# Graph network with on-chip edge sort, complex filters and feed-forward block

A Trainium2 kernel in raw Bass, and a series of changes to it. Each change is traced through the code, then its result is given.

The vector engine packs each edge into one fp32 key, `ends_int[0] * KEY_BASE + ends_int[1]`, on 128 partitions of 1024 elements, and sorts the 2^17 keys in 153 compare-exchange stages that alternate between `keys[0]` and `keys[1]`. A first sort carries keys only and yields neighbour and node lists; a second one, spread over chunks by `sort_between`, also carries the edge weights in `loads`. Three edge passes work in 51 rounds of 4 slots: the tensor engine turns gathered rows, the vector engine scans them, the tensor engine turns them back, and the scalar engine evacuates and stores them. Dense layers run as jobs over PSUM banks, ordered by `a_ready` with `a_taken` and `v_ready` with `v_taken`. Dependent vector instructions are ordered by `step`, which increments `dve_step` and waits for the new count.

## The inputs

The reference program's inputs, by name, type and shape:

~~~text
x: float32 [3125, 128]
src: int32 [103125]
dst: int32 [103125]
edge_weight: float32 [103125]
L0_gnn_W1r: float32 [128, 128]
L0_gnn_W1i: float32 [128, 128]
L0_gnn_b1r: float32 [128]
L0_gnn_b1i: float32 [128]
L0_gnn_t1r: float32 []
L0_gnn_t1i: float32 []
L0_gnn_eb1r: float32 [128]
L0_gnn_eb1i: float32 [128]
L0_gnn_W2r: float32 [128, 128]
L0_gnn_W2i: float32 [128, 128]
L0_gnn_b2r: float32 [128]
L0_gnn_b2i: float32 [128]
L0_gnn_t2r: float32 []
L0_gnn_t2i: float32 []
L0_gnn_eb2r: float32 [128]
L0_gnn_eb2i: float32 [128]
L1_gnn_W: float32 [128, 128]
L1_gnn_b: float32 [128]
L1_gnn_gamma: float32 [128]
L1_gnn_beta: float32 [128]
L2_gnn_W_in_w: float32 [128, 128]
L2_gnn_W_in_b: float32 [128]
L2_gnn_W_upd_w: float32 [256, 128]
L2_gnn_W_upd_b: float32 [128]
L2_gnn_W_out_w: float32 [128, 128]
L2_gnn_W_out_b: float32 [128]
L2_gnn_ln1_g: float32 [128]
L2_gnn_ln1_b: float32 [128]
L2_gnn_ln2_g: float32 [128]
L2_gnn_ln2_b: float32 [128]
L2_gnn_ffn1_w: float32 [128, 512]
L2_gnn_ffn1_b: float32 [512]
L2_gnn_ffn2_w: float32 [512, 128]
L2_gnn_ffn2_b: float32 [128]
L3_gnn_W: float32 [128, 128]
~~~

## The kernel

This version passes the check below. Parts that the changes do not touch are left out, as marked.

~~~python
from contextlib import ExitStack
import concourse.bass as bass
from concourse import mybir
ALU = mybir.AluOpType
ACT = mybir.ActivationFunctionType
F32 = mybir.dt.float32
I32 = mybir.dt.int32
U8 = mybir.dt.uint8
BF16 = mybir.dt.bfloat16
AX_X = mybir.AxisListType.X
P = 128
N = 3125
E = 103125
T = -(-N // P)
NP = T * P
TAIL = N - (T - 1) * P
GW = [512] * (NP // 512) + ([NP % 512] if NP % 512 else [])
G = len(GW)
EP, EF = 125, 825
SF = 1024
SORT_BITS = 17
KEY_BASE = 4096.0
PAD_KEY = 4096.0 * 4096.0 - 1.0
LEAVES = 2 * E // N
PAIRS = LEAVES // 2
SB = 32
CR = 3
CE = CR * PAIRS
CT = CR * T
PACK = 6
RC = 450
RG = -(-N // RC)
RS = RC // (CR * PACK)
CHUNKS0 = RG * RS * PACK
MT, MP = 10, CHUNKS0 // 10
OH = 5
CBANKS = 4
SLOTS = 4
ROUNDS = -(-E // (512 * SLOTS))
CHUNKS = ROUNDS * SLOTS
FFN = 512
NEG = -3.0e38
TWO_PI_HI = 6.28125
TWO_PI_LO = 6.283185307179586 - 6.28125
PI = 3.141592653589793
EPS = 1e-5
STAGES = [(k, s) for k in range(1, SORT_BITS + 1) for s in range(k - 1, -1, -1)]
LAST = len(STAGES) % 2
WORK = [3 if s >= 10 else 2 for _, s in STAGES]
BETWEEN = [[j for j in range(len(STAGES)) if sum(WORK[:j]) * 2 * CHUNKS // sum(WORK) == c] for c in range(2 * CHUNKS)]
NVEC = 23
ARG, SIN, TMP, MAG = 0, 4, 8, 12
B_, ABSB, SGN, POSB, NEGB, EX2, EX4, CH, SH, W0R, W0I, W1R, W1I = range(16, 42, 2)
assert EP * EF == E and LAST == 1
assert RC % (CR * PACK) == 0 and RS == T and RS % OH == 0 and RG % 2 == 1 and MT * MP == CHUNKS0 and MP <= P
assert PACK * CT <= 512 and CHUNKS0 * CE <= P * SF and RG * RC <= NP
assert 2 * E % N == 0 and LEAVES % 2 == 0 and N <= KEY_BASE
def gnn_kernel(nc, x, src, dst, edge_weight, W1r, W1i, b1r, b1i, t1r, t1i, eb1r, eb1i,
               W2r, W2i, b2r, b2i, t2r, t2i, eb2r, eb2i, L1_W, L1_b, gamma, beta,
               W_in, b_in, W_upd, b_upd, W_out, b_out, ln1_g, ln1_b, ln2_g, ln2_b,
               ffn1_w, ffn1_b, ffn2_w, ffn2_b, L3_W, out):
    with ExitStack() as ctx:
        def sb(name, shape, dt=F32):
            return ctx.enter_context(nc.sbuf_tensor(name, shape, dt))
        def sem(name):
            return ctx.enter_context(nc.semaphore(name))
        def dram(name, shape, dt=F32):
            return nc.dram_tensor(name, shape, dt, kind="Internal").ap()
# ... lines 69 to 77 left out
        tables = [dram(f"table_{i}", [NP, P]) for i in range(3)]
        scans = [dram(f"scan_{i}", [CHUNKS * 512, P]) for i in range(3)]
        ident = sb("ident", [P, P])
        ones = sb("ones", [P, P])
        iota_bf = sb("iota_bf", [P, P], BF16)
        gate_word = sb("gate_word", [P, SLOTS])
        node_no = sb("node_no", [P, T])
        node_last = sb("node_last", [P, 1])
        first_cols = sb("first_cols", [P, P])
        firsts = sb("firsts", [P, SF // SB])
        search = sb("search", [P, 5, T])
        search_int = sb("search_int", [P, 2, T], I32)
        looked_up = sb("looked_up", [P, T, SB])
        carry_row = sb("carry_row", [1, 1 + P])
        carry_parts = sb("carry_parts", [1, 2 * P])
        carry = sb("carry", [P, 1])
        iota_f = sb("iota_f", [P, P])
        pint = sb("pint", [P, 8], I32)
        bit_sign = sb("bit_sign", [P, 8])
        pair_sign = sb("pair_sign", [P, 8])
        wmat = {k: sb(f"w_{k}", [P, P]) for k in ("1r", "1i", "2r", "2i", "l1", "in", "out", "l3")}
        w_upd = sb("w_upd", [P, 2, P])
        w_ffn1 = sb("w_ffn1", [P, FFN])
        w_ffn2 = sb("w_ffn2", [P, FFN // P, P])
        wt = {k: sb(f"wt_{k}", [P, P]) for k in ("1r", "1i", "2r", "2i", "l1")}
        wt2i_neg = sb("wt2i_neg", [P, P])
        cols = sb("cols", [P, 16])
        COL = {k: i for i, k in enumerate(("b1r", "b1i", "eb1r", "eb1i", "b2r", "b2i", "eb2r", "b_in", "b_upd",
                                           "f0", "f1", "f2", "f3"))}
        vrow = sb("vrow", [1, 4, P])
        VROW = {k: i for i, k in enumerate(("l1_b", "b_in", "b_out", "f2b"))}
        vb = sb("vb", [P, 6, P])
        VB = {k: i for i, k in enumerate(("gamma", "beta", "ln1_g", "ln1_b", "ln2_g", "ln2_b"))}
        tv = sb("tv", [P, 4])
        sc = sb("sc", [P, 64])
        sci = sb("sci", [P, 4], I32)
        coef = [sb(f"coef{l}", [P, 7, P]) for l in range(2)]
        X = sb("X", [P, T, P])
# ... lines 116 to 123 left out
        areas = [sort_memory[:, i * SF:(i + 1) * SF] for i in range(6)]
        keys, loads = areas[0:2], areas[2:4]
        other_key, other_load = areas[4:6]
        ends_int = [a[0:EP, 0:EF].bitcast(I32) for a in areas[4:6]]
        above = sb("above", [P, SF], U8)
        ends = sb("ends", [P, T], I32)
        nv = sb("nv", [P, 8, T])
        NONEMPTY, DIS, DINV, WSUM = 3, 4, 5, 6
# ... lines 132 to 135 left out
        def flat(t):
            return t[:, :, :].rearrange("p a b -> p (a b)")
# ... lines 138 to 149 left out
        diag = T4[:, 0:SLOTS * 512].rearrange("p (s j f) -> p s j f", s=SLOTS, j=4)
        key_int = loads[0].bitcast(I32)
        nbr_int = loads[1].bitcast(I32)
        node_f = other_key
        restart_f = keys[1 - LAST]
        keep_f = loads[0]
        MW = MT * CE
        chunk_nbr, chunk_low, chunk_high = (shared[:, i * MW:(i + 1) * MW].bitcast(I32) for i in range(3))
        chunk_low_f, chunk_code_f = (T4[:, i * MW:(i + 1) * MW] for i in range(2))
        low_turned = keys[LAST].bitcast(BF16)[:, 0:CHUNKS0]
        code_turned = other_load.bitcast(BF16)[:, 0:CHUNKS0]
        oh_memory = sort_memory[:, 2 * SF:5 * SF].bitcast(BF16)
        PL, PC = PACK * P, PACK * CT
# ... lines 163 to 165 left out
        bank = [ctx.enter_context(nc.psum_tensor(f"bank{i}", [P, 512], F32)) for i in range(8)]
        ABANKS, VBANKS = 4, 3
# ... lines 168 to 180 left out
        AJ = {k: i for i, k in enumerate(ajobs)}
        VJ = {k: i for i, k in enumerate(vjobs)}
        def tiles(g):
            return range(4 * g, 4 * g + GW[g] // P)
        def gcols(g):
            return slice(512 * g, 512 * g + GW[g])
        def grows(buf, g):
            return buf[:, 4 * g:4 * g + GW[g] // P, :]
        loaded = {k: sem(f"loaded_{k}") for k in ("edges", "x", "weights", "vectors", "t")}
        x_zeroed = sem("x_zeroed")
        gated = [sem(f"gated{s}") for s in range(SLOTS)]
        const_step = sem("const_step")
        consts_ready = sem("consts_ready")
# ... lines 194 to 197 left out
        v_ready, v_taken = sem("v_ready"), sem("v_taken")
        dve_step = sem("dve_step")
        firsts_ready, firsts_stored = sem("firsts_ready"), sem("firsts_stored")
        looking, landed = sem("looking"), sem("landed")
# ... lines 202 to 238 left out
        def _(sp):
# ... lines 240 to 282 left out
            def load_group(g):
                sp.wait_ge(group_stored[g % 2], 16 * len(range(g % 2, RG, 2)))
                sp.wait_ge(sums_ready, RG + g - 1 if g else RG)
                sp.dma_start(count_cols[g % 2].rearrange("p t r -> p (t r)"), count_dram[g]).then_inc(group_loaded[g % 2], 16)
            for g in range(2):
# ... lines 288 to 290 left out
            for c, ends_of in enumerate((src, dst)):
                sp.dma_start(ends_int[c], ends_of.rearrange("(p f) -> p f", f=EF)).then_inc(loaded["edges"], 16)
            sp.dma_start(loads[0][0:EP, 0:EF], edge_weight.rearrange("(p f) -> p f", f=EF)).then_inc(loaded["edges"], 16)
            sp.wait_ge(ends_found, 1)
            sp.dma_start(ends_dram[0:1].rearrange("(o f) -> o f", o=1), node_last[0:1, :]).then_inc(ends_stored, 16)
# ... lines 296 to 302 left out
            def chunk_lists(i0, starts, weighted):
                by_chunk = m_dram[0:CHUNKS * 512].rearrange("(c p j) -> c p j", p=P, j=4)
                w_by_chunk = w_dram[0:CHUNKS * 512].rearrange("(c p j) -> c p j", p=P, j=4)
                starts_by_chunk = starts.rearrange("(c e) -> c e", e=512)
                with sp.Fori(i0 * ROUNDS, i0 * ROUNDS + ROUNDS) as i:
# ... lines 308 to 319 left out
            def store_table(i0):
                for g in range(G):
                    a = 4 * g
                    b = a + GW[g] // P
                    sp.wait_ge(table_ready, i0 * G + g + 1)
                    sp.dma_start(tables[i0][a * P:b * P, :].rearrange("(t p) f -> p t f", p=P), grows(R2, g))\
                        .then_inc(table_stored[i0], 16)
# ... lines 327 to 331 left out
            sp.wait_ge(list_ready, 4)
            sp.dma_start(w_dram.rearrange("(p f) -> p f", f=SF), loads[LAST]).then_inc(weights_stored, 16)
            sp.dma_start(other_key, keep_sum.rearrange("(p f) -> p f", f=SF)).then_inc(keep_loaded, 16)
            sp.wait_ge(wsum_ready, 1)
            sp.dma_start(wsum_dram.rearrange("(p f) o -> p (f o)", f=SF), keys[0]).then_inc(wsum_stored, 16)
            store_table(2)
            sp.wait_ge(weights_stored, 16)
            chunk_lists(2, keep_sum, True)
            sp.wait_ge(x_next, 4)
            sp.dma_start(out[0:(T - 1) * P, :].rearrange("(t p) f -> p t f", p=P), X[:, 0:T - 1, :]).then_inc(out_stored, 16)
            sp.dma_start(out[(T - 1) * P:N, :], X[0:TAIL, T - 1, :]).then_inc(out_stored, 16)
            sp.wait_ge(out_stored, 32)
        @block.gpsimd
        def _(pool):
            def gate(slot, count):
                pool.nop().then_inc(gated[slot], 1)
            pool.memset(ident[:, :], 0.0).then_inc(const_step, 1)
            pool.memset(ones[:, :], 1.0).then_inc(const_step, 1)
            pool.memset(node_last[:, :], -1.0).then_inc(const_step, 1)
            pool.memset(carry_row[:, :], 0.0).then_inc(const_step, 1)
            pool.iota(node_no[:, :], pattern=[[P, T]], base=0, channel_multiplier=1,
                      allow_small_or_imprecise_dtypes=True).then_inc(const_step, 1)
            pool.memset(T4[:, RG * RC:NP], 0.0).then_inc(const_step, 1)
            pool.memset(X[:, T - 1, :], 0.0).then_inc(x_zeroed, 1)
            pool.iota(pint[:, 0:1], pattern=[[0, 1]], base=0, channel_multiplier=1).then_inc(const_step, 1)
            pool.iota(iota_f[:, :], pattern=[[1, P]], base=0, channel_multiplier=0,
                      allow_small_or_imprecise_dtypes=True).then_inc(const_step, 1)
            pool.wait_ge(const_step, 8)
            pool.affine_select(out=ident[:, :], in_=ident[:, :], compare_op=ALU.not_equal, fill=1.0, base=0,
                               pattern=[[-1, P]], channel_multiplier=1).then_inc(const_step, 1)
            pool.wait_ge(const_step, 9)
            pool.tensor_copy(iota_bf[:, :], iota_f[:, :]).then_inc(consts_ready, 1)
            done = [0]
            def split(ins):
                done[0] += 1
                ins.then_inc(split_step, 1)
                pool.wait_ge(split_step, done[0])
            for j in range(-(-T // 2)):
                a, b = 2 * j, min(2 * j + 2, T)
                whole = stage_pair[:, a:b, :]
                high, mid, low = (part[:, a:b, :] for part in split_pair)
# ... lines 373 to 411 left out
        def _(pe):
            def a_bank(job):
                n = AJ[job]
                if n >= ABANKS:
                    pe.wait_ge(a_taken, n - ABANKS + 1)
                return bank[n % ABANKS]
            def v_bank(job):
                n = VJ[job]
                if n >= VBANKS:
                    pe.wait_ge(v_taken, n - VBANKS + 1)
                return bank[4 + n % VBANKS]
            def turn_tiles(name, source, a_bank_or_v, ready, wait_for=None):
                for g in range(G):
                    if wait_for:
                        pe.wait_ge(a_taken, AJ[wait_for, g] + 1)
                    b = a_bank_or_v((name, g))
                    for t in tiles(g):
                        mm = pe.transpose(b[:, (t % 4) * P:(t % 4 + 1) * P], source(t), ident[:, :])
                    mm.then_inc(ready, 1)
            def x_tile(t):
                return X[:, t, :]
            def cols_of(buf, t):
                return buf[:, t * P:(t + 1) * P]
            def rows_jobs(name, columns, weight, bias, wait_for):
                for g in range(G):
                    pe.wait_ge(a_taken, AJ[wait_for, g] + 1)
                    b = v_bank((name, g))
                    for t in tiles(g):
                        o = b[:, (t % 4) * P:(t % 4 + 1) * P]
                        mm = pe.matmul(o, cols_of(columns, t), weight, start=True, stop=bias is None)
                        if bias is not None:
                            mm = pe.matmul(o, ones[0:1, :], vrow[0:1, VROW[bias], :], start=False, stop=True)
                    mm.then_inc(v_ready, 1)
            pe.wait_ge(consts_ready, 1)
# ... lines 446 to 458 left out
            for j in range(-(-T // 2)):
                b = a_bank(("pair", j))
                for t in range(2 * j, min(2 * j + 2, T)):
                    o = b[:, (t % 2) * 256:(t % 2) * 256 + 256]
                    pe.matmul(o, cols_of(T2, t), coef[0][:, 0:2, :].rearrange("p a f -> p (a f)"), start=True, stop=False)
# ... lines 464 to 469 left out
            for name, source in (("low", chunk_low_f), ("code", chunk_code_f)):
                for j in range(-(-MT // 4)):
                    b = a_bank((name, j))
                    for t in range(4 * j, min(4 * j + 4, MT)):
                        mm = pe.transpose(b[0:CE, (t % 4) * MP:(t % 4 + 1) * MP], source[0:MP, t * CE:(t + 1) * CE],
                                          ident[0:MP, 0:MP])
                    mm.then_inc(a_ready, 1)
            pe.wait_ge(a_taken, AJ["code", -(-MT // 4) - 1] + 1)
            def build(g, i, first=False):
                pe.wait_ge(pack_ready[i % OH], g * (RS // OH * 2) + (i // OH * 2 + 2))
                held = i - CBANKS if i >= CBANKS else max(x for x in range(RS) if x % CBANKS == i) - RS
                if not first or held >= 0:
                    pe.wait_ge(built_taken, g * RS + (held + 1))
                for c in range(PACK):
                    mm = pe.matmul(bank[4 + i % CBANKS][:, c * CT:(c + 1) * CT], pack_lo[i % OH][0:CE, c, :],
                                   pack_hi[i % OH][0:CE, c, :], start=True, stop=True)
                mm.then_inc(built, 1)
            def own_rows(layer, g, hr, hi, free):
                w0r, w0i, w0i_neg = (coef[layer][:, c, :] for c in (4, 5, 6))
                own = bass.ds(g * RC, RC)
                par = bank_pair[0]
                if free is not None:
                    pe.wait_ge(z_taken, free)
                pe.matmul(bank[2 * par][:, 0:RC], w0r, hr[:, own], start=True, stop=False)
                pe.matmul(bank[2 * par][:, 0:RC], w0i_neg, hi[:, own], start=False, stop=False)
                if layer == 0:
                    pe.matmul(bank[2 * par + 1][:, 0:RC], w0i, hr[:, own], start=True, stop=False)
                    pe.matmul(bank[2 * par + 1][:, 0:RC], w0r, hi[:, own], start=False, stop=False)
            def neighbours(layer, t):
                par = bank_pair[0]
                for part in range(3):
                    end = t == T - 1 and part == 2
                    if layer == 0:
                        for c in range(2):
                            mm = pe.matmul(bank[2 * par + c][:, 0:RC], split_pair[part][:, t, c * P:(c + 1) * P],
                                           count_cols[par][:, t, :], start=False, stop=end)
                    else:
                        mm = pe.matmul(bank[2 * par][:, 0:RC], split_real[part][:, t, :], count_cols[par][:, t, :],
                                       start=False, stop=end)
                return mm
# ... lines 510 to 513 left out
            def sums_and_build(g, par, free):
                bank_pair[0] = par
                pe.wait_ge(built_taken, g * RS + RS)
                own_rows(0, g, T2, T3, free)
                for i in range(T):
                    build(g + 1, i)
                    mm = neighbours(0, i)
                mm.then_inc(sums_ready, 1)
# ... lines 522 to 550 left out
            for g in range(RG):
                bank_pair[0] = g % 2
                own_rows(1, g, T2, T3, RG + g - 1 if g >= 2 else None)
                pe.wait_ge(group_loaded[g % 2], 16 * (g // 2 + 1))
                for t in range(T):
# ... lines 556 to 559 left out
            def edge_chunks(i0, weighted):
                pe.wait_ge(a_taken, AJ[("xT1", "hT", "xT3")[i0], G - 1] + 1)
                pe.wait_ge(v_taken, VJ[("rows1", "rows2", "rows3")[i0], G - 1] + 1)
                with pe.Fori(i0 * ROUNDS, i0 * ROUNDS + ROUNDS) as i:
                    for s in range(SLOTS):
                        to_scan, to_rows = bank[s], bank[4 + s]
                        pe.wait_ge(rows_landed[s], i * 64 + 64)
                        pe.wait_ge(scanned[s], i)
                        if weighted:
                            pe.wait_ge(diag_ready[s], (i - i0 * ROUNDS) * 4 + 4)
                        for j in range(4):
                            o = to_scan[:, j:512:4]
                            if weighted:
                                mm = pe.matmul(o, rows[:, s, j, :], diag[:, s, j, :], start=True, stop=True)
                            else:
                                mm = pe.transpose(o, rows[:, s, j, :], ident[:, :])
                        mm.then_inc(turned[s], 1)
                        pe.wait_ge(scanned[s], i + 1)
                        pe.wait_ge(evac[s], i)
                        for j in range(4):
                            mm = pe.transpose(to_rows[:, j * P:(j + 1) * P], scn[:, s, j:512:4], ident[:, :])
                        mm.then_inc(back[s], 1)
                for s in range(SLOTS):
                    pe.wait_ge(evac[s], (i0 + 1) * ROUNDS)
# ... lines 584 to 603 left out
            b = v_bank(("carry", 0))
            pe.transpose(b[0:1, 0:P], keys[1][:, SF - 1:SF], ident[:, :])
            pe.transpose(b[0:1, P:2 * P], keys[0][:, SF - 1:SF], ident[:, :]).then_inc(v_ready, 1)
            pe.wait_ge(carry_ready, 2)
            pe.matmul(v_bank(("carry", 1))[:, 0:1], carry_row[0:1, 0:P], ones[0:1, 0:1], start=True, stop=True).then_inc(v_ready, 1)
            rows_jobs("v", T4, wmat["out"][:, :], "b_out", "uT")
            pe.wait_ge(y_ready, 1)
            turn_tiles("yT", lambda t: R2[:, t, :], a_bank, a_ready)
            for g in range(G):
# ... lines 613 to 621 left out
                for t in tiles(g):
                    o = b[:, (t % 4) * P:(t % 4 + 1) * P]
                    for c in range(FFN // P):
                        pe.matmul(o, hid[g % 2][:, c, (t % 4) * P:(t % 4 + 1) * P], w_ffn2[:, c, :], start=c == 0, stop=False)
                    mm = pe.matmul(o, ones[0:1, :], vrow[0:1, VROW["f2b"], :], start=False, stop=True)
                mm.then_inc(v_ready, 1)
            pe.wait_ge(x_next, 3)
# ... lines 629 to 632 left out
        def _(act):
            def take(job, out_ap, func=ACT.Copy, width=512, **more):
                n = AJ[job]
                act.wait_ge(a_ready, n + 1)
                act.activation(out_ap, bank[n % ABANKS][:, 0:width], func, **more).then_inc(a_taken, 1)
            def col(k, c=0):
                return cols[:, COL[k] + c:COL[k] + c + 1]
            def take_groups(name, buf, func=ACT.Copy, **more):
                for g in range(G):
                    take((name, g), buf(g), func, GW[g], **more)
# ... lines 643 to 657 left out
            for j in range(-(-T // 2)):
                n = 2 if 2 * j + 1 < T else 1
                take(("pair", j), stage_pair[:, 2 * j:2 * j + n, :].rearrange("p t f -> p (t f)"), width=256 * n)
            act.wait_ge(list_ready, 3)
            for name, target in (("low", low_turned), ("code", code_turned)):
                for j in range(-(-MT // 4)):
                    a, b = 4 * j * MP, min(4 * j + 4, MT) * MP
                    n = AJ[name, j]
                    act.wait_ge(a_ready, n + 1)
                    act.activation(target[0:CE, a:b], bank[n % ABANKS][0:CE, 0:b - a], ACT.Copy).then_inc(a_taken, 1)
            def take_counts(g, par):
                for i in range(RS):
                    act.wait_ge(built, g * RS + (i + 1))
                    act.activation(count_cols[par][:, :, i * CR * PACK:(i + 1) * CR * PACK],
                                   bank[4 + i % CBANKS][:, 0:PACK * CT].rearrange("p (r t) -> p t r", t=T),
                                   ACT.Copy, scale=2.0).then_inc(built_taken, 1)
            def take_sums(layer, g, par):
                own = bass.ds(g * RC, RC)
                act.wait_ge(sums_ready, layer * RG + g + 1)
                if layer == 0:
                    act.activation(T4[:, own], bank[2 * par + 1][:, 0:RC], ACT.Identity, bias=col("eb1i"))
                act.activation(T1[:, own], bank[2 * par][:, 0:RC], ACT.Identity, bias=col("eb1r" if layer == 0 else "eb2r"))\
                    .then_inc(z_taken, 1)
            act.wait_ge(split_done, -(-T // 2))
# ... lines 682 to 704 left out
            def root_of_variance():
                norms[0] += 1
                act.wait_ge(var_ready, norms[0])
                act.activation(st[:, 3, :], st[:, 2, :], ACT.Sqrt).then_inc(std_ready, 1)
            def edge_chunks(i0):
                by_chunk = scans[i0].rearrange("(c p j) f -> c p (j f)", p=P, j=4)
                with act.Fori(i0 * ROUNDS, i0 * ROUNDS + ROUNDS) as i:
                    for s in range(SLOTS):
                        act.wait_ge(back[s], i + 1)
                        act.wait_ge(stored[s], i * 16)
                        act.activation(turned_back[:, s, :], bank[4 + s][:, :], ACT.Copy).then_inc(evac[s], 1)
                        act.wait_ge(evac[s], i + 1)
                        act.dma_start(by_chunk[bass.ds((i - i0 * ROUNDS) * SLOTS + s, 1)].rearrange("o p f -> (o p) f"),
                                      turned_back[:, s, :]).then_inc(stored[s], 16)
# ... lines 719 to 743 left out
        def _(dve):
            steps = [0]
            def step(ins):
                steps[0] += 1
                ins.then_inc(dve_step, 1)
                dve.wait_ge(dve_step, steps[0])
            def s_(c, n=2):
                return sc[:, c:c + n]
# ... lines 752 to 760 left out
            step(dve.scalar_tensor_tensor(s_(ARG, 4), s_(TMP, 4), -TWO_PI_LO, s_(ARG, 4), ALU.mult, ALU.add))
            step(dve.tensor_scalar(s_(TMP, 4), s_(ARG, 4), PI, -2 * PI, ALU.is_gt, ALU.mult))
            step(dve.tensor_tensor(s_(ARG, 4), s_(ARG, 4), s_(TMP, 4), ALU.add))
            step(dve.tensor_scalar(s_(TMP, 4), s_(ARG, 4), -PI, 2 * PI, ALU.is_lt, ALU.mult))
            step(dve.tensor_tensor(s_(ARG, 4), s_(ARG, 4), s_(TMP, 4), ALU.add))
            step(dve.tensor_scalar(s_(ARG, 4), s_(ARG, 4), 3.1415925, -3.1415925, ALU.min, ALU.max))
            step(dve.tensor_scalar(s_(POSB), s_(B_), 0.0, None, ALU.is_gt))
            step(dve.tensor_scalar(s_(NEGB), s_(B_), 0.0, None, ALU.is_lt))
            step(dve.tensor_tensor(s_(SGN), s_(POSB), s_(NEGB), ALU.subtract))
            step(dve.tensor_tensor(s_(ABSB), s_(SGN), s_(B_), ALU.mult))
            dve.tensor_copy(s_(TMP), s_(B_)).then_inc(args_ready, 1)
            dve.wait_ge(loaded["edges"], 32)
            def make_keys():
                step(dve.memset(keys[0][:, :], PAD_KEY))
                step(dve.scalar_tensor_tensor(keys[0][0:EP, 0:EF], ends_int[0], KEY_BASE, ends_int[1], ALU.mult, ALU.add))
            make_keys()
            dve.wait_ge(consts_ready, 1)
            for j in range(1, 8):
                step(dve.tensor_scalar(pint[:, j:j + 1], pint[:, 0:1], j - 1, 1, ALU.logical_shift_right, ALU.bitwise_and))
            step(dve.tensor_copy(bit_sign[:, 0:7], pint[:, 1:8]))
            step(dve.tensor_scalar(bit_sign[:, 0:7], bit_sign[:, 0:7], -2.0, 1.0, ALU.mult, ALU.add))
            step(dve.tensor_tensor(pair_sign[:, 1:7], bit_sign[:, 1:7], bit_sign[:, 0:6], ALU.mult))
            dve.wait_ge(funcs_ready, 3)
            step(dve.tensor_scalar(s_(CH), s_(EX2), 0.5, 0.5, ALU.mult, ALU.add))
            step(dve.tensor_scalar(s_(SH), s_(EX2), -0.5, 0.5, ALU.mult, ALU.add))
            step(dve.tensor_tensor(s_(SH), s_(SH), s_(SGN), ALU.mult))
            step(dve.tensor_scalar(s_(MAG), s_(EX4), -0.5, 0.5, ALU.mult, ALU.add))
            dve.tensor_scalar(s_(MAG + 2), s_(EX4), -0.5 / root, 0.5 / root, ALU.mult, ALU.add).then_inc(args_ready, 1)
            dve.wait_ge(funcs_ready, 4)
            step(dve.tensor_tensor(s_(W0R), s_(SIN + 2), s_(CH), ALU.mult))
            step(dve.tensor_tensor(s_(W0R), s_(W0R), s_(MAG), ALU.add))
            step(dve.tensor_tensor(s_(W0I), s_(SIN), s_(SH), ALU.mult))
            step(dve.tensor_scalar(s_(W0I), s_(W0I), -1.0, None, ALU.mult))
            step(dve.tensor_tensor(s_(W1R), s_(SIN + 2), s_(SH), ALU.mult))
            step(dve.tensor_tensor(s_(TMP), s_(MAG + 2), s_(NEGB), ALU.mult))
            step(dve.scalar_tensor_tensor(s_(W1R), s_(W1R), 1.0 / root, s_(TMP), ALU.mult, ALU.add))
            step(dve.tensor_tensor(s_(W1I), s_(SIN), s_(CH), ALU.mult))
            step(dve.tensor_tensor(s_(TMP), s_(MAG + 2), s_(POSB), ALU.mult))
            step(dve.scalar_tensor_tensor(s_(W1I), s_(W1I), -1.0 / root, s_(TMP), ALU.mult, ALU.subtract))
            step(dve.tensor_scalar(s_(TMP), s_(W0I), -1.0, None, ALU.mult))
            step(dve.tensor_scalar(s_(TMP + 2), s_(W1I), -1.0, None, ALU.mult))
            for l in range(2):
                for c, w in enumerate((W1R, W1I, TMP + 2, W1R, W0R, W0I, TMP)):
                    step(dve.tensor_scalar(coef[l][:, c, :], ident[:, :], sc[:, w + l:w + l + 1], None, ALU.mult))
            dve.memset(above[:, :], 0).then_inc(coef_ready, 1)
            loads_at = [0]
            def exchange(j, with_loads):
                (k, s), cur = STAGES[j], j % 2
                def halves(buf, stride):
                    v = buf[:, :].rearrange("p (b two s) -> p b two s", two=2, s=stride)
                    return v[:, :, 0, :], v[:, :, 1, :]
                def flip_blocks(cur, k):
                    if k == 1:
                        v = keys[cur][:, :].rearrange("p (b two s) -> p b two s", two=2, s=2)[:, :, 1, :]
                    elif k < 10:
                        v = keys[cur][:, :].rearrange("p (b four s) -> p b four s", four=4, s=2 ** (k - 1))[:, :, 1:3, :]
                    else:
                        v = keys[cur][:, SF // 2:SF]
                    step(dve.tensor_scalar(v, v, -1.0, None, ALU.mult))
                def flip_partitions(cur, signs):
                    step(dve.tensor_scalar(keys[cur][:, :], keys[cur][:, :], signs, None, ALU.mult))
                def across(buf, other, s):
                    d = 2 ** s
                    if d < 32:
                        step(dve.stream_shuffle(other[:, :], buf[:, :], [p ^ d for p in range(32)]))
                    else:
                        for p0 in range(0, P, d):
                            step(dve.tensor_copy(other[p0:p0 + d, :], buf[p0 ^ d:(p0 ^ d) + d, :]))
                new = 1 - cur
                if s >= 10:
                    across(keys[cur], other_key, s - 10)
                    if with_loads:
                        across(loads[loads_at[0]], other_load, s - 10)
                    step(dve.scalar_tensor_tensor(keys[new][:, :], other_key, -1.0, keys[cur][:, :], ALU.mult, ALU.min))
                    if with_loads:
                        step(dve.tensor_tensor(above[:, :], keys[cur][:, :], keys[new][:, :], ALU.is_gt))
                        step(dve.copy_predicated(loads[loads_at[0]], above[:, :], other_load))
                    flip_partitions(new, pair_sign[:, s - 10:s - 9] if s > 10 else bit_sign[:, 0:1])
                    return
                if s == k - 1 and k <= 10:
                    flip_blocks(cur, k)
                    if k == 10:
                        flip_partitions(cur, bit_sign[:, 0:1])
                lo, hi = halves(keys[cur], 2 ** s)
                new_lo, new_hi = halves(keys[new], 2 ** s)
                dve.tensor_tensor(new_lo, lo, hi, ALU.min).then_inc(dve_step, 1)
                dve.tensor_tensor(new_hi, lo, hi, ALU.max).then_inc(dve_step, 1)
                steps[0] += 2
                if with_loads:
                    swap = above[:, 0:SF // 2].rearrange("p (b s) -> p b s", s=2 ** s)
                    at = loads_at[0]
                    loads_at[0] = 1 - at
                    w_lo, w_hi = halves(loads[at], 2 ** s)
                    new_w_lo, new_w_hi = halves(loads[1 - at], 2 ** s)
                    dve.tensor_tensor(swap, lo, hi, ALU.is_gt).then_inc(dve_step, 1)
                    dve.tensor_copy(loads[1 - at], loads[at]).then_inc(dve_step, 1)
                    steps[0] += 2
                    dve.wait_ge(dve_step, steps[0])
                    dve.copy_predicated(new_w_lo, swap, w_hi).then_inc(dve_step, 1)
                    dve.copy_predicated(new_w_hi, swap, w_lo).then_inc(dve_step, 1)
                    steps[0] += 2
                dve.wait_ge(dve_step, steps[0])
                if s == 0 and 10 <= k < SORT_BITS - 1:
                    flip_partitions(new, bit_sign[:, k - 9:k - 8])
            for j in range(len(STAGES)):
                exchange(j, False)
            last = LAST
            step(dve.tensor_copy(key_int, keys[last][:, :]))
            step(dve.tensor_scalar(nbr_int, key_int, int(KEY_BASE) - 1, None, ALU.bitwise_and))
            dve.tensor_scalar(nbr_int, nbr_int, float(N - 1), None, ALU.min).then_inc(list_ready, 1)
            step(dve.tensor_scalar(key_int, key_int, 12, None, ALU.logical_shift_right))
            dve.tensor_copy(node_f, key_int).then_inc(list_ready, 1)
            dve.wait_ge(list_ready, 2)
            dve.tensor_copy(firsts[:, :], node_f.rearrange("p (b e) -> p b e", e=SB)[:, :, 0]).then_inc(firsts_ready, 1)
            dve.tensor_scalar(first_cols[:, :], ones[:, :], node_f[:, 0:1], None, ALU.mult).then_inc(firsts_ready, 1)
            row_tests = T4[:, :].rearrange("p (t f) -> p t f", f=P)
            def nodes_of(width):
                return node_no[:, :].rearrange("p (t o) -> p t o", o=1).to_broadcast((P, T, width))
            dve.wait_ge(v_ready, VJ["firsts", 0] + 1)
# ... lines 880 to 885 left out
            dve.wait_ge(last_loaded, 16)
            dve.tensor_tensor(keep_f[:, 1:SF], node_f[:, 1:SF], node_f[:, 0:SF - 1], ALU.is_equal).then_inc(dve_step, 1)
            dve.tensor_tensor(keep_f[:, 0:1], node_f[:, 0:1], node_last[:, :], ALU.is_equal).then_inc(dve_step, 1)
            steps[0] += 2
            dve.wait_ge(dve_step, steps[0])
            dve.tensor_scalar(restart_f, keep_f, -NEG, NEG, ALU.mult, ALU.add).then_inc(list_ready, 1)
            dve.wait_ge(chunks_loaded, 16)
# ... lines 893 to 905 left out
            def one_hots(n, u):
                own = bass.ds(n * PACK, PACK)
                for v, each, out_ap, width in ((low_turned, each_low, pack_lo[u], P), (code_turned, each_code, pack_hi[u], CT)):
                    v = v[0:CE, own].rearrange("p (c o) -> p c o", o=1).to_broadcast((CE, PACK, width))
                    dve.tensor_tensor(out_ap[0:CE, :, :], v, each, ALU.is_equal).then_inc(pack_ready[u], 1)
# ... lines 911 to 917 left out
            dve.wait_ge(nodes_stored, 16)
            dve.memset(loads[0], 0.0).then_inc(weights_zeroed, 1)
            dve.wait_ge(landed, 16 * T)
            step(dve.tensor_tensor(looked_up[:, :, :], looked_up[:, :, :], nodes_of(SB), ALU.is_le))
# ... lines 922 to 925 left out
            def per_node(row, n=T, a=0):
                return row[:, a:a + n].rearrange("p (t o) -> p t o", o=1).to_broadcast((P, n, P))
            def on_all(k):
                return vb[:, VB[k], :].rearrange("p (o f) -> p o f", o=1).to_broadcast((P, T, P))
# ... lines 930 to 944 left out
            def take(job, do):
                n = VJ[job]
                dve.wait_ge(v_ready, n + 1)
                return do(bank[4 + n % VBANKS][:, 0:GW[job[1]]].rearrange("p (t f) -> p t f", f=P)).then_inc(v_taken, 1)
            def take_add(name, target, other):
                for g in range(G):
                    take((name, g), lambda b: dve.tensor_tensor(grows(target, g), b, grows(other, g), ALU.add))
                dve.wait_ge(v_taken, VJ[name, G - 1] + 1)
            def take_table(name, row, i0):
                for g in range(G):
                    if row is None:
                        take((name, g), lambda b: dve.tensor_copy(grows(R2, g), b))
                    else:
                        take((name, g), lambda b: dve.tensor_tensor(grows(R2, g), b, per_node(row, GW[g] // P, 4 * g), ALU.mult))
                    dve.wait_ge(v_taken, VJ[name, g] + 1)
                    dve.memset(st[:, 0, 0:1], 0.0).then_inc(table_ready, 1)
            def sort_between(chunk):
                for j in BETWEEN[chunk]:
                    exchange(j, True)
            def edge_chunks(i0, op0, op1, weighted):
                if weighted:
                    with dve.Fori(i0 * ROUNDS, i0 * ROUNDS + ROUNDS) as i:
                        scan_round(i0, i, op0, op1, weighted)
                else:
                    for i in range(i0 * ROUNDS, i0 * ROUNDS + ROUNDS):
                        scan_round(i0, i, op0, op1, weighted)
                dve.wait_ge(ends_landed, 16 * T * (i0 + 1))
            def scan_round(i0, i, op0, op1, weighted):
                if True:
                    for s in range(SLOTS):
                        if weighted:
                            dve.wait_ge(wq_landed[s], (i - i0 * ROUNDS) * 16 + 16)
                            dve.wait_ge(turned[s], i)
# ... lines 978 to 980 left out
                        before = (s - 1) % SLOTS
                        at_start = isinstance(i, int) and i == 0
                        dve.wait_ge(turned[s], i + 1)
                        dve.wait_ge(mask_landed[s], i * 16 + 16)
                        if not at_start:
                            dve.wait_ge(back[s], i)
                        if s or not at_start:
                            dve.wait_ge(scanned[before], i + 1 if s else i)
                        dve.tensor_tensor_scan(scn[:, s, :], mask[:, s, :], bank[s][:, :], scn[:, before, 511:512], op0, op1)\
                            .then_inc(scanned[s], 1)
# ... lines 991 to 1014 left out
            step(dve.tensor_tensor(search[:, 3, :], search[:, 2, :], search[:, 3, :], ALU.subtract))
            step(dve.tensor_scalar(nv[:, NONEMPTY, :], search[:, 3, :], 0.0, None, ALU.is_gt))
            dve.tensor_scalar(nv[:, DIS, :], search[:, 3, :], 1.0, None, ALU.add).then_inc(degrees_ready, 1)
            dve.wait_ge(roots_ready, 1)
# ... lines 1019 to 1036 left out
            edge_chunks(1, ALU.add, ALU.max, False)
            dve.memset(above[:, :], 0).then_inc(list_ready, 1)
            step(dve.tensor_tensor(R3[:, :, :], R3[:, :, :], R2[:, :, :], ALU.subtract))
            step(dve.tensor_tensor(R3[:, :, :], R3[:, :, :], per_node(nv[:, NONEMPTY, :]), ALU.mult))
            dve.memset(st[:, 0, 0:1], 0.0).then_inc(md_ready, 1)
            dve.wait_ge(keep_loaded, 16)
            dve.tensor_tensor_scan(keys[0], other_key, loads[LAST], 0.0, ALU.mult, ALU.add).then_inc(dve_step, 1)
            dve.tensor_tensor_scan(keys[1], other_key, other_key, 1.0, ALU.mult, ALU.min).then_inc(dve_step, 1)
            steps[0] += 2
            dve.wait_ge(dve_step, steps[0])
            dve.memset(st[:, 0, 0:1], 0.0).then_inc(carry_ready, 1)
            n = VJ["carry", 0]
# ... lines 1049 to 1057 left out
            dve.wait_ge(v_taken, n + 1)
            dve.scalar_tensor_tensor(keys[0], keys[1], carry[:, 0:1], keys[0], ALU.mult, ALU.add).then_inc(wsum_ready, 1)
            take_add("v", R1, X)
            layer_norm(R1, R2, "ln1_g", "ln1_b")
# ... lines 1062 to 1085 left out
_INS = ["x", "src", "dst", "edge_weight"]
# ... lines 1087 to 1092 left out
def kernel(**inputs):
# ... lines 1094 to 1099 left out
    for name in _INS:
        a = _np.ascontiguousarray(inputs[name])
        arrays[f"in_{name}_dram"] = a
        args.append(nc.dram_tensor(f"in_{name}_dram", a.shape, _mybir.dt.from_np(a.dtype), kind="ExternalInput").ap())
    out = nc.dram_tensor("out_0_dram", (N, P), _mybir.dt.float32, kind="ExternalOutput").ap()
# ... lines 1105 to 1108 left out
~~~

## The check

Each version is built for the chip and then run in the instruction-level simulator with its race detector on. The run must end, and the outputs must be finite and agree with the reference within bounds. A version can fail by a data race (a PSUM bank conflict among them), a semaphore race, a deadlock, NaN or inf, wrong values, a read of memory that it has not written, or a refusal by the build. The simulator fills memory that was never written with NaN and refuses most reads of bytes that still belong to an earlier tile.

## Change 1, to the kernel above

~~~diff
--- before.py
+++ after.py
@@ -959,7 +959,7 @@
                     dve.wait_ge(v_taken, VJ[name, g] + 1)
                     dve.memset(st[:, 0, 0:1], 0.0).then_inc(table_ready, 1)
             def sort_between(chunk):
-                for j in BETWEEN[chunk]:
+                for j in range(chunk * len(STAGES) // (2 * CHUNKS), (chunk + 1) * len(STAGES) // (2 * CHUNKS)):
                     exchange(j, True)
             def edge_chunks(i0, op0, op1, weighted):
                 if weighted:
~~~

The change makes `sort_between` take its stages from an even division of `STAGES` over `2 * CHUNKS` chunks instead of from the weighted table `BETWEEN`. Two things are to be checked: whether the ranges over all chunks cover every index of `STAGES` exactly once and in order, and whether no stage at its new place touches `keys`, `loads`, `other_key`, `other_load` or `above` while another engine uses them.

`STAGES` holds 17 * 18 / 2 = 153 entries. `ROUNDS` is 51 and `CHUNKS` 204, so `chunk` indexes 408 lists, 0 to 407. The range for one chunk ends at `(chunk + 1) * 153 // 408`, where the next begins; chunk 0 starts at 0 and chunk 407 ends at 153. Every stage therefore appears once, in ascending order. `cur` and `loads_at[0]` depend only on that order: 125 stages with `s < 10` toggle `loads_at[0]` from 0 to 1, which is `LAST`.

`exchange` issues only vector instructions and waits only on `dve_step`, so no other engine can hold it. Stage 0 moves from chunk 0 to chunk 2, stage 143 stays in 383, stage 152 moves from 405 to 407, and none moves to a lower chunk, so what the vector stream placed before a stage still precedes it. Afterwards SP reads `loads[LAST]` and refills `other_key` behind `sp.wait_ge(list_ready, 4)`. The fourth increment is on the `memset` of `above` that follows `edge_chunks(1, ALU.add, ALU.max, False)`, after the last stage's own `dve_step` wait.

Verdict: it passes the check.

Result: the version passed the check.

## Change 2, on top of change 1

~~~diff
--- before.py
+++ after.py
@@ -779,7 +779,7 @@
                 step(dve.tensor_scalar(pint[:, j:j + 1], pint[:, 0:1], j - 1, 1, ALU.logical_shift_right, ALU.bitwise_and))
             step(dve.tensor_copy(bit_sign[:, 0:7], pint[:, 1:8]))
             step(dve.tensor_scalar(bit_sign[:, 0:7], bit_sign[:, 0:7], -2.0, 1.0, ALU.mult, ALU.add))
-            step(dve.tensor_tensor(pair_sign[:, 1:7], bit_sign[:, 1:7], bit_sign[:, 0:6], ALU.mult))
+            step(dve.memset(bit_sign[:, 7:8], 1.0))
             dve.wait_ge(funcs_ready, 3)
             step(dve.tensor_scalar(s_(CH), s_(EX2), 0.5, 0.5, ALU.mult, ALU.add))
             step(dve.tensor_scalar(s_(SH), s_(EX2), -0.5, 0.5, ALU.mult, ALU.add))
@@ -803,7 +803,6 @@
                 for c, w in enumerate((W1R, W1I, TMP + 2, W1R, W0R, W0I, TMP)):
                     step(dve.tensor_scalar(coef[l][:, c, :], ident[:, :], sc[:, w + l:w + l + 1], None, ALU.mult))
             dve.memset(above[:, :], 0).then_inc(coef_ready, 1)
-            loads_at = [0]
             def exchange(j, with_loads):
                 (k, s), cur = STAGES[j], j % 2
                 def halves(buf, stride):
@@ -830,17 +829,23 @@
                 if s >= 10:
                     across(keys[cur], other_key, s - 10)
                     if with_loads:
-                        across(loads[loads_at[0]], other_load, s - 10)
-                    step(dve.scalar_tensor_tensor(keys[new][:, :], other_key, -1.0, keys[cur][:, :], ALU.mult, ALU.min))
+                        across(loads[cur], other_load, s - 10)
+                    where, way = bit_sign[:, s - 10:s - 9], bit_sign[:, k - 10:k - 9]
+                    step(dve.tensor_scalar(keys[cur][:, :], keys[cur][:, :], where, way, ALU.mult, ALU.mult))
+                    step(dve.tensor_scalar(other_key[:, :], other_key[:, :], where, way, ALU.mult, ALU.mult))
                     if with_loads:
-                        step(dve.tensor_tensor(above[:, :], keys[cur][:, :], keys[new][:, :], ALU.is_gt))
-                        step(dve.copy_predicated(loads[loads_at[0]], above[:, :], other_load))
-                    flip_partitions(new, pair_sign[:, s - 10:s - 9] if s > 10 else bit_sign[:, 0:1])
+                        step(dve.tensor_tensor(above[:, :], keys[cur][:, :], other_key[:, :], ALU.is_gt))
+                        step(dve.copy_predicated(loads[cur][:, :], above[:, :], other_load[:, :]))
+                    step(dve.tensor_tensor(keys[new][:, :], keys[cur][:, :], other_key[:, :], ALU.min))
+                    step(dve.tensor_scalar(keys[new][:, :], keys[new][:, :], where, way, ALU.mult, ALU.mult))
+                    if with_loads:
+                        step(dve.tensor_copy(loads[new][:, :], loads[cur][:, :]))
                     return
-                if s == k - 1 and k <= 10:
-                    flip_blocks(cur, k)
-                    if k == 10:
-                        flip_partitions(cur, bit_sign[:, 0:1])
+                if s == min(k, 10) - 1:
+                    if k <= 10:
+                        flip_blocks(cur, k)
+                    if k >= 10:
+                        flip_partitions(cur, k)
                 lo, hi = halves(keys[cur], 2 ** s)
                 new_lo, new_hi = halves(keys[new], 2 ** s)
                 dve.tensor_tensor(new_lo, lo, hi, ALU.min).then_inc(dve_step, 1)
@@ -848,20 +853,18 @@
                 steps[0] += 2
                 if with_loads:
                     swap = above[:, 0:SF // 2].rearrange("p (b s) -> p b s", s=2 ** s)
-                    at = loads_at[0]
-                    loads_at[0] = 1 - at
-                    w_lo, w_hi = halves(loads[at], 2 ** s)
-                    new_w_lo, new_w_hi = halves(loads[1 - at], 2 ** s)
+                    w_lo, w_hi = halves(loads[cur], 2 ** s)
+                    new_w_lo, new_w_hi = halves(loads[new], 2 ** s)
                     dve.tensor_tensor(swap, lo, hi, ALU.is_gt).then_inc(dve_step, 1)
-                    dve.tensor_copy(loads[1 - at], loads[at]).then_inc(dve_step, 1)
+                    dve.tensor_copy(loads[new][:, :], loads[cur][:, :]).then_inc(dve_step, 1)
                     steps[0] += 2
                     dve.wait_ge(dve_step, steps[0])
                     dve.copy_predicated(new_w_lo, swap, w_hi).then_inc(dve_step, 1)
                     dve.copy_predicated(new_w_hi, swap, w_lo).then_inc(dve_step, 1)
                     steps[0] += 2
                 dve.wait_ge(dve_step, steps[0])
-                if s == 0 and 10 <= k < SORT_BITS - 1:
-                    flip_partitions(new, bit_sign[:, k - 9:k - 8])
+                if s == 0 and 10 <= k < SORT_BITS:
+                    flip_partitions(new, k)
             for j in range(len(STAGES)):
                 exchange(j, False)
             last = LAST
~~~

The change rewrites the cross-partition stages of `exchange` to use `bit_sign` columns in place of `pair_sign`, indexes the weights by `loads[cur]` and `loads[new]`, and passes `k` to `flip_partitions`. Two things are to be checked: whether `flip_partitions` multiplies `keys` by a per-partition sign at each of its calls, and whether the sorted weights end in `loads[LAST]` after the last stage.

`def flip_partitions(cur, signs)` is untouched and hands `signs` to `tensor_scalar` as the factor of an `ALU.mult`. The calls now pass `k`, an integer, at `s == 9` for k = 10 to 17 and after `s == 0` for k = 10 to 16. At k = 10 every partition is thus multiplied by 10 and none is negated. All partitions sort ascending where odd ones must descend, so stage (11, 10) compares two ascending runs, which is no bitonic sequence. The second call does not undo the first either: the factors multiply to (10 * 11 * ... * 16)^2 * 17, about 5.7e16.

For the weights, both branches fill `loads[new]`, and stage 152 has `cur` 0 and `new` 1, so they end in `loads[LAST]`, though permuted by the wrong comparisons.

`key_int` is a copy of `keys[last]`, from which the node comes by a shift of 12 and the neighbour by a mask of 4095. Every nonzero key now exceeds int32, so neither field names the edge's ends, and the aggregation joins the wrong nodes.

Verdict: it gives wrong values.

Result: the version gave wrong values.

~~~text
output 0 (3125, 128): relative error 1.026e+00 (under 2e-2 is asked for); farthest at (1690, 56): 3.72808837890625 for 0.1473177671432495
~~~

## Change 3, on top of change 1

~~~diff
--- before.py
+++ after.py
@@ -860,8 +860,8 @@
                     dve.copy_predicated(new_w_hi, swap, w_lo).then_inc(dve_step, 1)
                     steps[0] += 2
                 dve.wait_ge(dve_step, steps[0])
-                if s == 0 and 10 <= k < SORT_BITS - 1:
-                    flip_partitions(new, bit_sign[:, k - 9:k - 8])
+                if s == 0 and 10 <= k < SORT_BITS:
+                    flip_partitions(new, k)
             for j in range(len(STAGES)):
                 exchange(j, False)
             last = LAST
~~~

The change extends the sign flip after the `s == 0` stages in `exchange` to `k = SORT_BITS - 1` and passes `k` to `flip_partitions` in place of a `bit_sign` column. Two things are to be checked: whether `flip_partitions` multiplies `keys[new]` by the intended per-partition sign when given `k`, and whether `keys` then carries the signs that the `s >= 10` stages of the next `k` expect.

`def flip_partitions(cur, signs)` passes `signs` to `tensor_scalar` as the factor of an `ALU.mult`. The call `flip_partitions(new, k)` therefore multiplies every partition by 10 after k = 10, by 11 after k = 11, and so on up to 16. No partition changes sign, and the factors multiply to 57,657,600.

At k = 10, `s == 9`, `flip_partitions(cur, bit_sign[:, 0:1])` gives the keys the sign of partition bit 0. Stage (11, 10) needs the product of the signs of bits 0 and 1, but receives bit 0 alone, so its minimum of the key and the negated partner ignores bit 1. Its closing flip by `bit_sign[:, 0:1]` leaves all keys non-negative. Stage (12, 11) then takes the minimum of a non-negative key and a negated non-negative partner, which is always the latter: both partitions swap and nothing is compared.

The lists are decoded from `key_int`, a copy of `keys[last]`, with a shift of 12 and a mask of 4095. Any edge whose `ends_int[0]` is at least 1 has a key of 4096 or more, and the magnitude of the scaled key exceeds int32. Order and decoded ends are both wrong.

Verdict: it gives wrong values.

Result: the version gave wrong values.

~~~text
output 0 (3125, 128): relative error 1.131e+00 (under 2e-2 is asked for); farthest at (2384, 56): 3.665458917617798 for 0.09203379601240158
~~~
